# A change to a kernel

A Trainium2 kernel in raw Bass. Each change is traced through the code before it is run; then its result is given, and at the end why.

## The inputs

The reference program's inputs, by name, type and shape:

~~~text
L0_attn_x: float32 [1, 2048, 128]
L0_attn_ln_g: float32 [128]
L0_attn_ln_b: float32 [128]
L0_attn_w1_w: float32 [128, 128]
L0_attn_w1_b: float32 [128]
L0_attn_v1_w: float32 [128, 128]
L0_attn_v1_b: float32 [128]
L0_attn_w2_w: float32 [128, 128]
L0_attn_w2_b: float32 [128]
L0_attn_conv_w: float32 [128, 1, 3]
L0_attn_A_log: float32 [128, 16]
L0_attn_D_skip: float32 [128]
L0_attn_W_dt: float32 [128, 128]
L0_attn_b_dt: float32 [128]
L0_attn_W_B: float32 [128, 16]
L0_attn_W_C: float32 [128, 16]
L0_ffn_Wr: float32 [128, 8]
L0_ffn_br: float32 [8]
L0_ffn_W1: float32 [8, 128, 512]
L0_ffn_b1: float32 [8, 512]
L0_ffn_W2: float32 [8, 512, 128]
L0_ffn_b2: float32 [8, 128]
L0_c: float32 [1, 128]
L0_wmod: float32 [128, 768]
L1_attn_Wq: float32 [128, 128]
L1_attn_bq: float32 [128]
L1_attn_Wk: float32 [128, 128]
L1_attn_bk: float32 [128]
L1_attn_Wv: float32 [128, 128]
L1_attn_bv: float32 [128]
L1_attn_Wo: float32 [128, 128]
L1_attn_bo: float32 [128]
L1_ffn_router_w: float32 [8, 128]
L1_ffn_w1: float32 [8, 128, 512]
L1_ffn_w2: float32 [8, 512, 128]
L1_c: float32 [1, 128]
L1_wmod: float32 [128, 768]
~~~

## The kernel

This version passes the check below. Parts that the changes do not touch are left out, as marked.

~~~python
from contextlib import ExitStack
import numpy as np
import concourse.bass as bass
from concourse import mybir
F32 = mybir.dt.float32
BF16 = mybir.dt.bfloat16
ALU = mybir.AluOpType
ACT = mybir.ActivationFunctionType
AX = mybir.AxisListType
D = 128
L = 2048
C = 512
NC = L // C
TILES = L // 128
# ... lines 15 to 20 stand in the diff
COL = {n: i for i, n in enumerate(COLS)}
A_LOG = len(COLS)
NCOLS = A_LOG + NS
MATS = ["w1", "v1", "w2", "W_dt", "W_BC", "WqT", "WkT", "WvT", "WoT", "ident", "mean", "group", "rotate", "bv_rows"]
MAT = {n: i for i, n in enumerate(MATS)}
SA, CA, GA, SB, CB, GB = range(6)
NE = 8
HC = 4
CAP = 308
REP = 128 // NE
ROUNDS = 8
I32 = mybir.dt.int32
NH = 16
HD = D // NH
UN = 4
KT = TILES
# ... lines 37 to 52 left out
STREAM = maxima_stream()
# ... lines 54 to 58 left out
AHEAD = 2
def build(nc, xT_in, cols_in, mats_in, wmod_in, bcsel_in, router_in, digits_in, cos_in, sin_in, zero_in, spread_in, moe_in, out):
    with ExitStack() as ctx:
# ... lines 62 to 66 left out
        def sem(name):
            return ctx.enter_context(nc.semaphore(name))
        psum = ctx.enter_context(nc.psum_tensor("psum", [128, 8, C], F32))
        def banks(b, n):
            return psum[:, b:b + n, :].rearrange("p b c -> p (b c)")
        cols = sb("cols", [128, NCOLS])
        mats = sb("mats", [128, len(MATS), 128])
        wmod = sb("wmod", [128, 12, 128])
        bcsel_f = sb("bcsel_f", [128, 2 * NS])
        bcsel = sb("bcsel", [128, 2 * NS], BF16)
# ... lines 77 to 91 left out
        def col(name):
            return cols[:, COL[name]:COL[name] + 1]
# ... lines 94 to 108 left out
        thr = {n: sb(f"thr_{n}", [128, 1], I32) for n in ["low", "try", "add"]}
# ... lines 110 to 123 left out
        ssm_scope, ssm_sb = phase()
        x1pad = ssm_sb("x1pad", [128, L + 2])
        conv_a = ssm_sb("conv_a", [128, 2, C])
        conv_b = ssm_sb("conv_b", [128, 2, C])
        vT = ssm_sb("vT", [128, L])
        uT = ssm_sb("uT", [128, L])
        dt_x = ssm_sb("dt_x", [128, L])
        dt_z = ssm_sb("dt_z", [128, L])
        dt_w = ssm_sb("dt_w", [128, L])
        dt_ln = ssm_sb("dt_ln", [128, L])
        conv_y, bc_r1, dt_abs, dt_e, dt_r = h0T, normT, dt_z, dt_z, dt_ln
        dtT = ssm_sb("dtT", [128, L])
        dtuT = ssm_sb("dtuT", [128, L])
        bc_p1 = ssm_sb("bc_p1", [128, L], BF16)
        bc_p2 = ssm_sb("bc_p2", [128, L], BF16)
        bc_parts = ssm_sb("bc_parts", [128, L], BF16)
        expA = ssm_sb("expA", [128, NS])
# ... lines 141 to 147 stand in the diff
        yvT = dt_x
        ssm_scope.close()
        moe_scope, moe_sb = phase()
        gate_eq = moe_sb("gate_eq", [128, L])
        gate_rank = moe_sb("gate_rank", [128, L])
        gate_valid = moe_sb("gate_valid", [128, L])
        gate_bc = moe_sb("gate_bc", [128, 2, L])
        hidden = moe_sb("hidden", [128, 2, HC, C])
        gated = moe_sb("gated", [128, 2, C])
        moe_acc = moe_sb("moe_acc", [128, L])
        moe_scope.close()
        attn_scope, attn_sb = phase()
        qkT = [attn_sb(n, [128, L]) for n in ("qT", "kT")]
        cosT = attn_sb("cosT", [128, L])
        sinT = attn_sb("sinT", [128, L])
        attn_scope.close()
# ... lines 164 to 200 left out
        x1_ps = sem("x1_ps")
        v_ps = sem("v_ps")
        x1_ready = sem("x1_ready")
        v_ready = sem("v_ready")
        pad_ready = sem("pad_ready")
        conv_step = sem("conv_step")
        conv_ready = sem("conv_ready")
        u_ready = sem("u_ready")
        dt_ps = sem("dt_ps")
        bc_ps = sem("bc_ps")
        dt_x_ready = sem("dt_x_ready")
        bc_p1_ready = sem("bc_p1_ready")
        bc_r1_ready = sem("bc_r1_ready")
        bc_p2_ready = sem("bc_p2_ready")
        bc_parts_ready = sem("bc_parts_ready")
        dt_abs_ready = sem("dt_abs_ready")
# ... lines 217 to 231 stand in the diff
        carry_done = sem("carry_done")
        y_added = sem("y_added")
        y_seeded = sem("y_seeded")
        yv_ready = sem("yv_ready")
        w2_ps = sem("w2_ps")
        w2_o_ready = sem("w2_o_ready")
        thr_count_done = sem("thr_count_done")
        qk_ps, qk_raw, rot_ps = sem("qk_ps"), sem("qk_raw"), sem("rot_ps")
        tables_in = sem("tables_in")
        cos_ready, sin_ready, roped = sem("cos_ready"), sem("sin_ready"), sem("roped")
        hi_ready, rest_ready, mid_ready, lo_ready = (sem(n) for n in ("hi_ready", "rest_ready", "mid_ready", "lo_ready"))
        parts_stored = sem("parts_stored")
        stack_step, stacks_clear = sem("stack_step"), sem("stacks_clear")
        stack_in = [sem(f"stack_in{u}") for u in range(UN)]
        av_ps, v_pad, v_all_ready, v_head_ready = sem("av_ps"), sem("v_pad"), sem("v_all_ready"), sem("v_head_ready")
        s1_ps, s1_read, row_copied, max_step, max_parts_ready = (sem(n) for n in ("s1_ps", "s1_read", "row_copied", "max_step", "max_parts_ready"))
# ... lines 248 to 260 left out
        def ln_steps(first, count, *parts):
            for s in range(NC * first, NC * (first + count) + 3):
                for part, behind in parts:
                    if NC * first <= s - behind < NC * (first + count):
                        part(s - behind)
        def c_bank(hf, k):
            return 2 if k == 0 else (6, 4)[hf]
        def chunk(t, c):
            return t[:, c * C:(c + 1) * C]
        def half(t, hf):
            return t[:, hf * HALF:(hf + 1) * HALF]
        @block.sync
        def _(sp):
            sp.dma_start(cols[:], cols_in).then_inc(params_in, 16)
# ... lines 275 to 280 left out
            def moe(layer):
                m = ms[layer]
                w1_in, w2_in = moe_in[layer][:2]
                def weights(e, k):
                    at = bass.ds(e, 1)
                    sp.dma_start(w1s[:, k, :], w1_in[at].rearrange("o p f -> (o p) f")).then_inc(m["weights_in"][k], 16)
                    sp.dma_start(w2s[:, k, :, :], w2_in[at].rearrange("o p c d -> (o p) c d")).then_inc(m["weights_in"][k], 16)
                    if layer == 0:
                        b1_in, b2_in = moe_in[layer][2:]
                        sp.dma_start(b1s[:, k, :], b1_in[at].rearrange("o p c -> (o p) c")).then_inc(m["weights_in"][k], 16)
                        sp.dma_start(b2s[:, k, :], b2_in[at].rearrange("o p c -> (o p) c")).then_inc(m["weights_in"][k], 16)
                def gates(e, k):
                    sp.dma_start(gate_bc[:, k, :], gates_dram[layer][bass.ds(e, 1)].rearrange("o t -> (o t)").partition_broadcast(128)).then_inc(m["gates_in"][k], 16)
# ... lines 294 to 304 left out
                with sp.Fori(1, NE // 2) as i:
# ... lines 306 to 309 left out
            def attention():
# ... lines 311 to 314 left out
                for hf in range(2):
                    sp.wait_ge(lo_ready, 4 * hf + 4)
                    sp.wait_ge(mid_ready, 4 * hf + 4)
                    for j in range(2):
                        at = slice(hf * HALF, (hf + 1) * HALF)
                        sp.dma_start(parts_dram[j][:, :, at], qk_parts[j][:, :, at]).then_inc(parts_stored, 16)
                sp.wait_ge(parts_stored, 64)
                sp.wait_ge(stacks_clear, 1)
                def stack(h, u):
                    rows = bass.ds(h * HD, HD)
# ... lines 325 to 337 left out
                with sp.Fori(0, NH // UN - 1) as i:
                    for u in range(UN):
                        h = i * UN + u
                        sp.wait_ge(o_copied, h + 2)
                        store(u, sums_dram[bass.ds(h, 1)].rearrange("o j t -> (o j) t"), lambda j: o_dram[bass.ds(h * HD, HD), j, :])
                        sp.wait_ge(s2_ps, h * 2 * KT + 2 * KT)
                        stack(h + UN, u)
                for u in range(UN):
# ... lines 346 to 352 left out
                    at = slice(h * HD, (h + 1) * HD)
                    store(u, sums[at, :], lambda j: attnT[at, j * C:(j + 1) * C])
# ... lines 355 to 361 left out
        def _(pe):
# ... lines 363 to 370 left out
            def layer_norms(first, *sources):
                def mean(n):
# ... lines 373 to 377 left out
                    if k > first:
                        pe.wait_ge(ln_xc_ready, n - NC + 1)
                    mm(psum[:, c, :], mat("mean"), chunk(sources[k - first], c), start=True, stop=True).then_inc(ln_mean_ready, 1)
                def var(n):
                    c = n % NC
                    pe.wait_ge(ln_sq_ready, n + 1)
                    if n // NC > first:
# ... lines 385 to 396 left out
                ln_steps(first, len(sources), (var, 2), (spread_rstd, 3), (mean, 0))
            def ssm_inputs():
                for c in range(NC):
                    pe.wait_ge(normed_ready, c + 1)
                    mm(psum[:, c, :], mat("w1"), chunk(normT, c), start=True, stop=True).then_inc(x1_ps, 1)
                    mm(psum[:, 4 + c, :], mat("v1"), chunk(normT, c), start=True, stop=True).then_inc(v_ps, 1)
                for c in range(NC):
                    pe.wait_ge(x1_ready, c + 1)
                    pe.wait_ge(v_ready, c + 1)
                    pe.wait_ge(u_ready, c + 1)
                    mm(psum[:, c, :], mat("W_dt"), chunk(uT, c), start=True, stop=True).then_inc(dt_ps, 1)
                    mm(psum[:, 4 + c, :], mat("W_BC"), chunk(uT, c), start=True, stop=True).then_inc(bc_ps, 1)
            def ssm_scan():
                def spread(bank, hf, column, done):
                    for j in range(2):
                        at = hf * HALF + j * C
# ... lines 413 to 420 stand in the diff
                    spread(c_bank(hf, k), hf, column + NS, c_bc_ready)
                def add_y(hf, n, slot, last):
                    pe.wait_ge(g_ready, n + 3)
                    for j in range(2):
                        i = mm(psum[:, 4 + 2 * hf + j, :], mat("ident"), ssm_g[:, slot, j * C:(j + 1) * C],
# ... lines 426 to 461 stand in the diff
                    if c == 0:
                        pe.wait_ge(g_ready, 2 * NS + 2)
                    mm(psum[:, c, :], mat("w2"), chunk(yvT, c), start=True, stop=True).then_inc(w2_ps, 1)
            def route(layer, done):
                m = ms[layer]
                pe.wait_ge(router_loaded, 32)
                for t in range(TILES):
                    if t % TPC == 0:
                        pe.wait_ge(normed_ready, done + t // TPC + 1)
                    i = mm(psum[:, 4, t * NE:(t + 1) * NE], normT[:, t * 128:(t + 1) * 128], router_w[layer],
                           start=True, stop=True)
                i.then_inc(m["logits_ready"], 1)
                pe.wait_ge(m["wide_ready"], 1)
                pe.wait_ge(ln_xn_ready, done + 2 * NC)
                for t in range(TILES):
                    i = mm(psum[:, t // TPC, (t % TPC) * 128:(t % TPC + 1) * 128],
                           ln_xc[:, t * 128:(t + 1) * 128], mat("ident"), start=True, stop=True)
                i.then_inc(m["rep_ps"], 1)
                if layer == 0:
                    with pe.Fori(0, ROUNDS) as r:
                        pe.wait_ge(m["thr_step"], r * 6 + 3)
                        mm(psum[:, 5, 0:1], mat("group"), thr_f["keep"][:], start=True, stop=True).then_inc(m["thr_counted"], 1)
            def experts(layer):
                m = ms[layer]
                pe.wait_ge(m["rep_ready"], 1)
                pe.sem_inc(m["out_ps"], 2)
# ... lines 488 to 503 left out
                def pair(i, last=False):
                    for q in range(2 * NC):
                        if q + 1 < 2 * NC:
                            up(i, (q + 1) // NC, (q + 1) % NC)
                        elif not last:
# ... lines 509 to 511 left out
                with pe.Fori(0, NE // 2 - 1) as i:
                    pair(i)
                pair(NE // 2 - 1, last=True)
# ... lines 515 to 537 left out
            def attention():
                pe.wait_ge(v_all_ready, TILES)
                pe.wait_ge(sin_ready, 2 * NC)
                pe.sem_inc(pv_done, 4)
# ... lines 542 to 563 left out
                def scores(h, u, t):
# ... lines 565 to 568 left out
                    for j in range(2):
                        at = b * HALF + j * C
                        i = mm(psum[:, 2 * b + j, :], k_stack[:, u, kt * 128:(kt + 1) * 128], q_stack[:, u, at:at + C], start=True, stop=True)
# ... lines 572 to 606 left out
                with pe.Fori(0, NH // UN - 1) as i:
# ... lines 608 to 611 left out
            def attention_out():
                pe.wait_ge(inv_ready, 1)
                pe.wait_ge(p_ready, 2 + 2 * KT * NH)
                for i in range(HD):
                    j = mm(banks(0, 4)[:, i * SPAN:(i + 1) * SPAN], spread_sums[:, i, :], sums[:], start=True, stop=True)
# ... lines 617 to 625 left out
            ssm_inputs()
# ... lines 627 to 639 left out
        def _(act):
            f = nc.scalar.activation
            def modulation():
                act.dma_start(wmod[:], wmod_in).then_inc(wmod_loaded, 16)
                act.wait_ge(params_in, 48)
                f(silu_c[:], cols[:, COL["c0"]:COL["c0"] + 2], ACT.Silu).then_inc(silu_c_ready, 1)
            def layer_norms(first, *results):
# ... lines 647 to 652 left out
                def std(n):
# ... lines 654 to 657 left out
                    f(ln_std[:, c % 2, :], psum[:, 4 + c, 0:TPC], ACT.Sqrt, bias=eps_col[:]).then_inc(ln_std_ready, 1)
                def scaled(n):
                    c = n % NC
                    dst, scale, bias, ready = results[n // NC - first]
                    if n == 0:
                        act.wait_ge(mod_ready, 2)
                    act.wait_ge(ln_xn_ready, n + 1)
                    f(chunk(dst, c), ln_xn[:, c % 2, :], ACT.Identity, scale=scale, bias=bias).then_inc(ready, 1)
                ln_steps(first, len(results), (square, 1), (std, 2), (scaled, 3))
            def ssm_inputs():
                for c in range(NC):
                    act.wait_ge(x1_ps, c + 1)
                    f(x1pad[:, 1 + c * C:1 + (c + 1) * C], psum[:, c, :], ACT.Identity,
                      bias=col("w1_b")).then_inc(x1_ready, 1)
                    act.wait_ge(v_ps, c + 1)
                    f(chunk(vT, c), psum[:, 4 + c, :], ACT.Silu, bias=col("v1_b")).then_inc(v_ready, 1)
# ... lines 674 to 708 stand in the diff
                    act.wait_ge(w2_ps, c + 1)
                    if c >= 2:
                        act.wait_ge(ln_in_ready, NC + c - 1)
                    f(proj_o[:, c % 2, :], psum[:, c, :], ACT.Identity, bias=gated_w2b[:],
                      scale=modc(0, GA)).then_inc(w2_o_ready, 1)
            def route(layer):
                m = ms[layer]
                act.wait_ge(m["route_step"], 3)
                f(rt["prob"][:], rt["logit"][:], ACT.Exp).then_inc(m["exp_ready"], 1)
                act.wait_ge(m["rep_ps"], 1)
                f(gates_rep[:], banks(0, 4), ACT.Identity).then_inc(m["rep_ready"], 1)
            def experts(layer):
                m = ms[layer]
                act.sem_inc(m["hid_ready"], HC)
                with act.Fori(0, NE // 2) as i:
                    for k in range(2):
                        for tb in range(NC):
                            n = i * 2 * NC + (k * NC + tb)
                            act.wait_ge(m["out_ps"], n + 1)
                            for hc in range(HC):
                                act.wait_ge(m["hid_ps"], n * HC + (hc + 1))
                                if layer == 0:
                                    i_ = f(hidden[:, tb % 2, hc, :], psum[:, hc, :], ACT.Silu, bias=b1s[:, k, hc:hc + 1])
# ... lines 732 to 734 left out
            def attention_inputs():
                def raw(m):
                    c, j = m // 2, m % 2
                    act.wait_ge(qk_ps, m + 1)
                    f(chunk(qkT[j], c), psum[:, 4 + j, :], ACT.Identity, bias=col(("bq", "bk")[j])).then_inc(qk_raw, 1)
                def hi(m):
                    c, j = m // 2, m % 2
                    act.wait_ge(roped, m + 1)
                    f(chunk(qk_parts[j][:, 0, :], c), chunk(qkT[j], c), ACT.Identity).then_inc(hi_ready, 1)
                def mid(m):
                    c, j = m // 2, m % 2
                    act.wait_ge(rest_ready, m + 1)
                    f(chunk(qk_parts[j][:, 1, :], c), qk_rest[:, m % 2, :], ACT.Identity).then_inc(mid_ready, 1)
# ... lines 748 to 756 left out
            def attention():
                act.sem_inc(p_ready, 2)
                act.sem_inc(o_copied, 1)
                for k in range(2):
                    act.sem_inc(o_stored[k], 16 * STORES)
                def row(hs, u, p):
                    act.wait_ge(s1_ps, hs * SN + (p + 1))
                    x = STREAM[p][2]
                    f(q_stack[0:SHIFT, u, x * C:(x + 1) * C], psum[0:SHIFT, 4 + p % RING, :], ACT.Identity).then_inc(row_copied, 1)
                def head(h, u, turn, following=True):
                    for t in range(2 * KT):
# ... lines 768 to 771 left out
                        f(probs[:, kt % 4, b * HALF:(b + 1) * HALF], banks(2 * b, 2), ACT.Exp, scale=SCALE).then_inc(p_ready, 1)
                        for p in range(SN):
                            at = 2 * (STREAM[p][0] - AHEAD) + (1 if STREAM[p][0] == KT else 2)
                            if following and STREAM[p][1] == "row" and t == at:
# ... lines 776 to 778 left out
                    f(o_sb[:, u % 2, :], psum[:, 7, :], ACT.Identity).then_inc(o_copied, 1)
                act.sem_inc(row_copied, ROWS)
# ... lines 781 to 783 left out
                with act.Fori(0, NH // UN - 1) as i:
# ... lines 785 to 788 left out
            def attention_out():
                for c in range(NC):
# ... lines 791 to 793 left out
                    f(proj_o[:, c % 2, :], psum[:, 4 + c, :], ACT.Identity, bias=gated_bo[:],
                      scale=modc(1, GA)).then_inc(wo_o_ready, 1)
            modulation()
            layer_norms(0, (h0T, modc(0, CA), modc(0, SA), ln_in_ready), (normT, col("ln_g"), col("ln_b"), normed_ready))
            ssm_inputs()
            ssm_scan()
            ssm_out()
            layer_norms(2, (normT, modc(0, CB), modc(0, SB), normed_ready))
            route(0)
            experts(0)
            layer_norms(3, (normT, modc(1, CA), modc(1, SA), normed_ready))
            attention_inputs()
            attention()
            attention_out()
            layer_norms(4, (normT, modc(1, CB), modc(1, SB), normed_ready))
            route(1)
            experts(1)
# ... lines 811 to 825 stand in the diff
                pool.wait_ge(ln_in_ready, 2 * NC * (layer + 1))
                g.memset(moe_acc[:], 0.0).then_inc(m["acc_done"], 1)
                with pool.Fori(0, NE // 2) as i:
                    for k in range(2):
                        for tb in range(NC):
                            n = i * 2 * NC + (k * NC + tb)
                            pool.wait_ge(m["out_gated"], n + 3)
                            pool.wait_ge(m["acc_done"], n + 2)
                            g.tensor_tensor(chunk(moe_acc, tb), chunk(moe_acc, tb), gated[:, tb % 2, :],
                                            ALU.add).then_inc(m["acc_done"], 1)
            def attention_inputs():
                pool.wait_ge(ln_in_ready, 3 * NC)
                for t in (q_stack, k_stack):
                    g.memset(t[:], 0.0).then_inc(stack_step, 1)
                pool.wait_ge(stack_step, 2)
                g.memset(k_stack[0:SHIFT], -1.0).then_inc(stacks_clear, 1)
                pool.wait_ge(tables_in, 48)
                for m in range(2 * NC):
                    c, j = m // 2, m % 2
                    pool.wait_ge(qk_raw, m + 1)
                    if m >= 2:
                        pool.wait_ge(roped, m - 1)
                    g.tensor_tensor(rope_cos[:, m % 2, :], chunk(qkT[j], c), chunk(cosT, c), ALU.mult).then_inc(cos_ready, 1)
                g.memset(v_head[:], 0.0).then_inc(v_pad, 1)
                g.memset(v_all[:, :, :, HD:HD + 1], 1.0).then_inc(v_pad, 1)
            def attention():
                pool.wait_ge(v_pad, 2)
                pool.wait_ge(v_all_ready, TILES)
                def head(h, u):
                    g.tensor_copy(v_head[:, u, :, 0:HD + 1], v_all[:, :, bass.ds(h, 1), :].rearrange("p k o d -> p k (o d)")).then_inc(v_head_ready, 1)
                for u in range(UN):
                    head(u, u)
                with pool.Fori(1, NH // UN) as i:
# ... lines 859 to 864 stand in the diff
            attention()
            experts(1)
        @block.vector
        def _(dve):
            v = nc.vector
            def modulation():
                v.memset(eps_col[:], EPS).then_inc(misc_step, 1)
                v.memset(x1pad[:, 0:1], 0.0).then_inc(pad_ready, 1)
                v.memset(x1pad[:, L + 1:L + 2], 0.0).then_inc(pad_ready, 1)
                dve.wait_ge(params_in, 48)
                v.tensor_copy(ident_b[:], mat("ident")).then_inc(misc_step, 1)
                v.tensor_copy(bcsel[:], bcsel_f[:]).then_inc(bcsel_ready, 1)
                v.tensor_scalar(diag_skip[:], mat("ident"), col("D_skip"), None, ALU.mult).then_inc(diag_ready, 1)
                dve.wait_ge(mod_ps_ready, 1)
                v.tensor_copy(mod[:], psum[:, 7, 0:12]).then_inc(mod_step, 1)
                dve.wait_ge(mod_step, 1)
# ... lines 881 to 883 left out
                v.tensor_scalar(scales, scales, 1.0, None, ALU.add).then_inc(mod_step, 1)
                v.tensor_scalar(sign, gates, 0.0, 2.0, ALU.is_ge, ALU.mult).then_inc(mod_step, 1)
                dve.wait_ge(mod_step, 3)
                v.tensor_scalar(sign, sign, -1.0, None, ALU.add).then_inc(mod_step, 1)
                dve.wait_ge(mod_step, 4)
                v.tensor_tensor(size, gates, sign, ALU.mult).then_inc(mod_step, 1)
                dve.wait_ge(mod_step, 5)
                v.scalar_tensor_tensor(gates, size, 0.25, sign, ALU.max, ALU.mult).then_inc(mod_step, 1)
                dve.wait_ge(mod_step, 6)
                v.tensor_tensor(gated_bo[:], col("bo"), modc(1, GA), ALU.mult).then_inc(mod_ready, 1)
                v.tensor_tensor(gated_w2b[:], col("w2_b"), modc(0, GA), ALU.mult).then_inc(mod_ready, 1)
            def layer_norms(first, *sources):
                def centre(n):
                    c = n % NC
                    dve.wait_ge(ln_mean_ready, n + 1)
                    if n // NC > first:
                        dve.wait_ge(ln_xn_ready, n - NC + 1)
                    v.tensor_tensor(chunk(ln_xc, c), chunk(sources[n // NC - first], c), psum[:, c, :], ALU.subtract).then_inc(ln_xc_ready, 1)
# ... lines 902 to 907 left out
                def normed(n):
                    c = n % NC
                    dve.wait_ge(ln_bc_ready, n + 1)
                    if n // NC <= 1 and 2 <= n < NC + 2:
                        dve.wait_ge(ln_in_ready, n - 1)
                    elif n >= 2:
                        dve.wait_ge(normed_ready, n - 1 - NC)
                    v.tensor_tensor(ln_xn[:, c % 2, :], chunk(ln_xc, c), psum[:, 4 + c, :], ALU.mult).then_inc(ln_xn_ready, 1)
                ln_steps(first, len(sources), (normed, 3), (centre, 0), (rstd, 2))
            def ssm_inputs():
                dve.wait_ge(pad_ready, 2)
                for c in range(NC):
                    s, at = c % 2, c * C
                    dve.wait_ge(x1_ready, min(c + 2, NC))
                    v.tensor_scalar(conv_a[:, s, :], x1pad[:, at:at + C], col("conv0"), None, ALU.mult).then_inc(conv_step, 1)
                    dve.wait_ge(conv_step, 2 * c + 1)
                    v.scalar_tensor_tensor(conv_b[:, s, :], x1pad[:, at + 1:at + 1 + C], col("conv1"), conv_a[:, s, :],
                                           ALU.mult, ALU.add).then_inc(conv_step, 1)
# ... lines 926 to 978 stand in the diff
                for c in range(NC):
                    dve.wait_ge(ready, c + 1)
                    v.tensor_tensor(chunk(xT, c), chunk(xT, c), proj_o[:, c % 2, :], ALU.add).then_inc(ln_in_ready, 1)
            def route(layer):
                m = ms[layer]
                steps = [0]
                def step(i):
                    steps[0] += 1
                    i.then_inc(m["route_step"], 1)
                    dve.wait_ge(m["route_step"], steps[0])
                def wide(t):
                    return t[:].unsqueeze(2).to_broadcast([128, TILES, NE])
                def each(t):
                    return t.unsqueeze(1).to_broadcast([128, TILES, NE])
                logits = psum[:, 4, 0:TILES * NE].rearrange("p (t e) -> p t e", e=NE)
                dve.wait_ge(m["logits_ready"], 1)
                if layer == 0:
                    step(v.tensor_tensor(rt["logit"][:], logits, each(router_b), ALU.add))
# ... lines 997 to 999 left out
                step(v.tensor_tensor(rt["logit"][:], rt["logit"][:], wide(rs["max"]), ALU.subtract))
                dve.wait_ge(m["exp_ready"], 1)
                step(v.tensor_reduce(rs["sum"][:], rt["prob"][:], AX.X, ALU.add))
                step(v.reciprocal(rs["inv"][:], rs["sum"][:]))
                step(v.tensor_tensor(rt["prob"][:], rt["prob"][:], wide(rs["inv"]), ALU.mult))
                def best(src, top, out):
                    step(v.tensor_reduce(rs[top][:], rt[src][:], AX.X, ALU.max))
                    step(v.tensor_tensor(rt["eq"][:], rt[src][:], wide(rs[top]), ALU.is_equal))
                    step(v.tensor_tensor(rt["eq"][:], rt["eq"][:], each(expert_no), ALU.mult))
# ... lines 1009 to 1011 left out
                step(v.scalar_tensor_tensor(rt["rest"][:], rt["best1"][:], -4.0, rt["prob"][:], ALU.mult, ALU.add))
                best("rest", "top2", "best2")
                step(v.tensor_tensor(rt["best1"][:], rt["best1"][:], rt["best2"][:], ALU.add))
                step(v.tensor_tensor(rt["gate"][:], rt["best1"][:], rt["prob"][:], ALU.mult))
                if layer == 1:
                    step(v.tensor_tensor(rs["sum"][:], rs["top1"][:], rs["top2"][:], ALU.add))
                    step(v.reciprocal(rs["inv"][:], rs["sum"][:]))
                    step(v.tensor_tensor(rt["gate"][:], rt["gate"][:], wide(rs["inv"]), ALU.mult))
                v.tensor_copy(gate_wide, rt["gate"][:].unsqueeze(3).to_broadcast([128, TILES, NE, REP])).then_inc(m["wide_ready"], 1)
            def keep_capacity():
# ... lines 1022 to 1024 left out
                with dve.Fori(0, ROUNDS) as r:
                    at = bass.ds(r, 1)
                    dve.wait_ge(m["thr_step"], r * 6 + 1)
                    v.tensor_tensor(thr["try"][:], thr["low"][:], digits[:, at], ALU.bitwise_or).then_inc(m["thr_step"], 1)
                    dve.wait_ge(m["thr_step"], r * 6 + 2)
                    v.tensor_scalar(gate_eq[:], gates_rep[:], thr["try"][:].bitcast(F32), None, ALU.is_ge,
                                    ALU.add, accum_out=thr_f["count"][:]).then_inc(thr_count_done, 1)
# ... lines 1032 to 1034 left out
                    v.tensor_scalar(thr["add"][:], psum[:, 5, 0:1], -1.0, digit_size[:, at], ALU.add, ALU.mult).then_inc(m["thr_step"], 1)
                    dve.wait_ge(m["thr_step"], r * 6 + 4)
                    v.tensor_tensor(thr["low"][:], thr["low"][:], thr["add"][:], ALU.bitwise_or).then_inc(m["thr_step"], 3)
# ... lines 1038 to 1044 left out
                step(v.tensor_scalar(gate_eq[:], gates_rep[:], low, None, ALU.is_gt, ALU.add, accum_out=thr_f["count"][:]))
                step(v.tensor_scalar(thr_f["quota"][:], thr_f["count"][:], -1.0, float(CAP), ALU.mult, ALU.add))
                step(v.tensor_scalar(gate_eq[:], gates_rep[:], low, None, ALU.is_equal))
                step(v.tensor_tensor_scan(gate_rank[:], gate_eq[:], gate_eq[:], 0.0, ALU.add, ALU.max))
                step(v.scalar_tensor_tensor(gate_eq[:], gate_rank[:], thr_f["quota"][:], gate_eq[:], ALU.is_le, ALU.mult))
                step(v.scalar_tensor_tensor(gate_eq[:], gates_rep[:], low, gate_eq[:], ALU.is_gt, ALU.add))
                v.tensor_tensor(gate_valid[:], gates_rep[:], gate_eq[:], ALU.mult).then_inc(m["gates_final"], 1)
            def experts(layer):
                m = ms[layer]
                dve.sem_inc(m["out_gated"], 2)
                with dve.Fori(0, NE // 2) as i:
                    for k in range(2):
                        dve.wait_ge(m["gates_in"][k], (i + 1) * 16)
                        for tb in range(NC):
# ... lines 1059 to 1062 left out
                            if layer == 0:
                                j = v.scalar_tensor_tensor(o, a, b2s[:, k, :], g, ALU.add, ALU.mult)
                            else:
                                j = v.tensor_tensor(o, a, g, ALU.mult)
                            j.then_inc(m["out_gated"], 1)
                for c in range(NC):
                    dve.wait_ge(m["acc_done"], 2 + NE * NC - (NC - 1 - c))
                    v.scalar_tensor_tensor(chunk(xT, c), chunk(moe_acc, c), modc(layer, GB), chunk(xT, c),
                                           ALU.mult, ALU.add).then_inc(ln_in_ready, 1)
            def attention_inputs():
                dve.wait_ge(tables_in, 48)
                def rope(m):
                    c, j = m // 2, m % 2
                    dve.wait_ge(rot_ps, m + 1)
                    v.tensor_tensor(rope_sin[:, m % 2, :], psum[:, 6 + j, :], chunk(sinT, c), ALU.mult).then_inc(sin_ready, 1)
                    dve.wait_ge(sin_ready, m + 1)
                    dve.wait_ge(cos_ready, m + 1)
                    v.tensor_tensor(chunk(qkT[j], c), rope_cos[:, m % 2, :], rope_sin[:, m % 2, :], ALU.add).then_inc(roped, 1)
                def rest(m):
# ... lines 1082 to 1086 left out
                    v.tensor_tensor(qk_rest[:, m % 2, :], chunk(qkT[j], c), chunk(qk_parts[j][:, 0, :], c), ALU.subtract).then_inc(rest_ready, 1)
                def low(m):
# ... lines 1089 to 1091 left out
                    v.tensor_tensor(chunk(qk_parts[j][:, 2, :], c), qk_rest[:, m % 2, :], chunk(qk_parts[j][:, 1, :], c), ALU.subtract).then_inc(lo_ready, 1)
# ... lines 1093 to 1101 left out
                for t in range(TILES):
                    dve.wait_ge(av_ps, TPC * (t // TPC) + TPC)
                    src = psum[:, t // TPC, (t % TPC) * 128:(t % TPC + 1) * 128].rearrange("p (h d) -> p h d", h=NH)
                    v.tensor_tensor(v_all[:, t, :, 0:HD], src, bv, ALU.add).then_inc(v_all_ready, 1)
            def attention():
                dve.sem_inc(s1_read, RING)
                def head(hs, u):
                    for p in range(SN):
# ... lines 1110 to 1115 left out
                        if qt % 4 == 3 and c == NC - 1:
# ... lines 1117 to 1122 left out
                            v.tensor_tensor(max_parts[:, g, :, 1], row_max[:, g, :], max_parts[:, g, :, 0], ALU.subtract).then_inc(max_parts_ready, 1)
                with dve.Fori(0, NH // UN) as i:
# ... lines 1125 to 1130 left out
                for c in range(NC):
                    dve.wait_ge(inv_ps, c + 1)
                    v.tensor_tensor(chunk(attnT, c), chunk(attnT, c), psum[:, c, :], ALU.mult).then_inc(attn_ready, 1)
            modulation()
            dve.sem_inc(y_added, 2)
            layer_norms(0, xT, h0T)
            ssm_inputs()
# ... lines 1138 to 1150 left out
def kernel(**inputs):
# ... lines 1152 to 1161 left out
    vectors = {
        "ln_g": g["L0_attn_ln_g"], "ln_b": g["L0_attn_ln_b"], "w1_b": g["L0_attn_w1_b"], "v1_b": g["L0_attn_v1_b"],
        "w2_b": g["L0_attn_w2_b"], "b_dt": g["L0_attn_b_dt"], "D_skip": g["L0_attn_D_skip"],
# ... lines 1165 to 1169 left out
    cols = np.concatenate([np.stack([vectors[n] for n in COLS], 1), g["L0_attn_A_log"]], 1)
# ... lines 1171 to 1183 left out
    spread = ((p[:, :, None] % HD == np.arange(HD)[None, :, None]) & (p[:, :, None] // HD == np.arange(128) // HD)).astype(np.float32)
# ... lines 1185 to 1189 left out
    arrays = {"xT_in": g["L0_attn_x"][0].T, "cols_in": cols, "mats_in": mats, "wmod_in": wmod, "bcsel_in": bcsel,
              "router_in": router, "digits_in": digit.astype(np.int32),
              "cos_in": np.cos(angles), "sin_in": np.sin(angles), "zero_in": np.zeros((SHIFT, L // 2), np.float32),
              "spread_in": spread}
# ... lines 1194 to 1208 left out
~~~

## The check

Each version is built for the chip and then run in the instruction-level simulator with its race detector on. The run must end, and the outputs must be finite and agree with the reference within bounds. A version can fail by a data race, a semaphore race, a deadlock, NaN or inf, wrong values, a read of memory that it has not written, or a refusal by the build. The simulator fills memory that was never written with NaN and refuses most reads of bytes that still belong to an earlier tile. The race detector takes semaphore waits and drains, with what follows from them, as order. Queue order serves between TensorE's matmuls and transposes, except in the row-tile case below; on another engine it does not order a compute instruction's write after an earlier compute instruction's read, whatever the distance. It also counts as data races, when nothing orders them, two engines on one PSUM bank and 32-partition quadrant, reads included; two matmuls from different row tiles of one tiling mode into one bank and quadrant; and two Pool instructions in which different Q7 cores both read or both write the same 16 partitions, the cores being counted from each operand's start partition. A wait on an engine's compute instruction covers its earlier compute instructions. Most reads of SBUF or PSUM bytes last written under another tensor's name are refused, padding included.

## Change 1, to the kernel above

~~~diff
--- before.py
+++ after.py
@@ -15,6 +15,7 @@
 TPC = C // 128
 HALF = L // 2
 NS = 16
+UNS = 4
 EPS = 1e-5
 COLS = ["ln_g", "ln_b", "w1_b", "v1_b", "w2_b", "b_dt", "D_skip", "conv0", "conv1", "conv2",
         "c0", "c1", "bq", "bk", "bo", "part1", "part2"]
@@ -141,7 +142,8 @@
         negA = ssm_sb("negA", [128, NS])
         ssm_dA = ssm_sb("ssm_dA", [128, 2, HALF])
         ssm_b = dt_z[:].rearrange("p (k t) -> p k t", k=2)
-        ssm_dBu = ssm_sb("ssm_dBu", [128, 2, HALF])
+        ssm_dBu_even = dt_w[:, :HALF]
+        ssm_dBu_odd = dt_ln[:].rearrange("p (k t) -> p k t", k=2)
         ssm_h = ssm_sb("ssm_h", [128, 2, HALF])
         ssm_g = ssm_sb("ssm_g", [128, 2, HALF])
         ssm_carry = ssm_sb("ssm_carry", [128, NS])
@@ -217,15 +219,16 @@
         dt_z_ready = sem("dt_z_ready")
         dt_w_ready = sem("dt_w_ready")
         dt_ln_ready = sem("dt_ln_ready")
-        dt_step = sem("dt_step")
+        dt_e_ready = sem("dt_e_ready")
+        dt_r_ready = sem("dt_r_ready")
         dt_ready = sem("dt_ready")
         dtu_ready = sem("dtu_ready")
         expA_ready = sem("expA_ready")
         negA_ready = sem("negA_ready")
         b_bc_ready = sem("b_bc_ready")
         c_bc_ready = sem("c_bc_ready")
-        b_bc_used = sem("b_bc_used")
-        dBu_ready = sem("dBu_ready")
+        b_copied = sem("b_copied")
+        dBu_even, dBu_odd = sem("dBu_even"), sem("dBu_odd")
         g_ready = sem("g_ready")
         dA_ready = sem("dA_ready")
         scan_done = sem("scan_done")
@@ -413,8 +416,11 @@
                         i = mm(psum[:, bank + j, :], bcsel[:, bass.ds(column, 1)].to_broadcast([128, 128]),
                                bc_parts[:, at:at + C], start=True, stop=True)
                     i.then_inc(done, 1)
-                def spread_b(hf, n, column):
-                    pe.wait_ge(b_bc_used, n + 1)
+                def spread_b(hf, n, k, nth, column):
+                    if k % 2:
+                        pe.wait_ge(dBu_even, nth + 1)
+                    else:
+                        pe.wait_ge(b_copied, nth)
                     spread(0, hf, column, b_bc_ready)
                 def spread_c(hf, n, k, column):
                     pe.wait_ge(g_ready, n + 1)
@@ -426,36 +432,38 @@
                                start=False, stop=last, skip_group_check=True)
                     i.then_inc(y_added, 1)
                 def state(hf, i, k, first=False, last=False):
-                    n = i * 2 + (hf * NS + k)
-                    column = i * 2 + k
-                    spread_c(hf, n, k, column)
+                    n = i * UNS + (hf * NS + k)
+                    nth = i * (UNS // 2) + (hf * NS // 2 + k // 2)
+                    column = i * UNS + k
+                    spread_c(hf, n, k % 2, column)
                     if not last:
-                        spread_b(hf, n + 1, column + 1)
+                        spread_b(hf, n + 1, k + 1, nth + k % 2, column + 1)
                     elif hf == 0:
-                        spread_b(1, n + 1, 0)
+                        spread_b(1, n + 1, 0, nth + 1, 0)
                     if not first:
-                        add_y(hf, n - 1, 1 - k, False)
+                        add_y(hf, n - 1, (k + 1) % 2, False)
                     if last:
-                        add_y(hf, n, k, True)
+                        add_y(hf, n, k % 2, True)
                 pe.wait_ge(bc_parts_ready, 2)
                 pe.wait_ge(dt_x_ready, 2)
+                pe.wait_ge(dt_abs_ready, 2)
                 pe.wait_ge(bcsel_ready, 1)
                 pe.wait_ge(diag_ready, 1)
-                spread_b(0, 0, 0)
+                spread(0, 0, 0, b_bc_ready)
                 for hf in range(2):
                     for j in range(2):
                         i = mm(psum[:, 4 + 2 * hf + j, :], diag_skip[:], chunk(uT, 2 * hf + j),
                                start=True, stop=False, skip_group_check=True)
                     i.then_inc(y_seeded, 1)
-                    state(hf, 0, 0, first=True)
-                    if hf:
-                        pe.wait_ge(yv_ready, 1)
-                    state(hf, 0, 1)
-                    with pe.Fori(1, NS // 2 - 1) as i:
-                        for k in range(2):
+                    for k in range(UNS):
+                        if hf and k == 1:
+                            pe.wait_ge(yv_ready, 1)
+                        state(hf, 0, k, first=k == 0)
+                    with pe.Fori(1, NS // UNS - 1) as i:
+                        for k in range(UNS):
                             state(hf, i, k)
-                    state(hf, NS // 2 - 1, 0)
-                    state(hf, NS // 2 - 1, 1, last=True)
+                    for k in range(UNS):
+                        state(hf, NS // UNS - 1, k, last=k == UNS - 1)
             def ssm_out():
                 for c in range(NC):
                     pe.wait_ge(yv_ready, c // 2 + 1)
@@ -674,35 +682,33 @@
                 for c in range(NC):
                     act.wait_ge(conv_ready, c + 1)
                     f(chunk(uT, c), chunk(conv_y, c), ACT.Silu).then_inc(u_ready, 1)
-                f(expA[:], cols[:, A_LOG:A_LOG + NS], ACT.Exp).then_inc(expA_ready, 1)
                 for hf in range(2):
                     act.wait_ge(dt_ps, 2 * hf + 2)
-                    f(half(dt_x, hf), banks(2 * hf, 2), ACT.Identity, bias=col("b_dt")).then_inc(dt_x_ready, 1)
-                    act.wait_ge(dt_x_ready, hf + 1)
-                    f(half(dt_abs, hf), half(dt_x, hf), ACT.Abs).then_inc(dt_abs_ready, 1)
+                    f(half(dt_abs, hf), banks(2 * hf, 2), ACT.Abs, bias=col("b_dt")).then_inc(dt_abs_ready, 1)
                     act.wait_ge(bc_ps, 2 * hf + 2)
                     f(half(bc_p1, hf), banks(4 + 2 * hf, 2), ACT.Identity).then_inc(bc_p1_ready, 1)
+                f(expA[:], cols[:, A_LOG:A_LOG + NS], ACT.Exp).then_inc(expA_ready, 1)
                 for hf in range(2):
                     act.wait_ge(dt_abs_ready, hf + 1)
                     f(half(dt_z, hf), half(dt_abs, hf), ACT.Exp, scale=-1.0).then_inc(dt_z_ready, 1)
-                    act.wait_ge(bc_r1_ready, hf + 1)
-                    f(half(bc_p2, hf), half(bc_r1, hf), ACT.Identity).then_inc(bc_p2_ready, 1)
                 for hf in range(2):
                     act.wait_ge(dt_w_ready, hf + 1)
                     f(half(dt_ln, hf), half(dt_w, hf), ACT.Ln).then_inc(dt_ln_ready, 1)
+                    f(half(dt_x, hf), banks(2 * hf, 2), ACT.Relu, bias=col("b_dt")).then_inc(dt_x_ready, 1)
             def ssm_scan():
                 act.wait_ge(negA_ready, 1)
                 for hf in range(2):
                     act.wait_ge(dt_ready, hf + 1)
-                    with act.Fori(0, NS // 2) as i:
-                        for k in range(2):
-                            n = i * 2 + (hf * NS + k)
-                            act.wait_ge(b_bc_ready, n + 1)
-                            act.wait_ge(dBu_ready, n + 1)
-                            f(ssm_b[:, k, :], banks(0, 2), ACT.Identity).then_inc(b_bc_used, 1)
+                    with act.Fori(0, NS // UNS) as i:
+                        for k in range(UNS):
+                            n = i * UNS + (hf * NS + k)
+                            if k % 2:
+                                act.wait_ge(b_bc_ready, n + 1)
+                                act.wait_ge(dBu_odd, i * (UNS // 2) + (hf * NS // 2 + k // 2 + 1))
+                                f(ssm_b[:, k // 2, :], banks(0, 2), ACT.Identity).then_inc(b_copied, 1)
                             act.wait_ge(scan_done, n + 1)
-                            f(ssm_dA[:, k, :], half(dtT, hf), ACT.Exp,
-                              scale=negA[:, bass.ds(i * 2 + k, 1)]).then_inc(dA_ready, 1)
+                            f(ssm_dA[:, k % 2, :], half(dtT, hf), ACT.Exp,
+                              scale=negA[:, bass.ds(i * UNS + k, 1)]).then_inc(dA_ready, 1)
             def ssm_out():
                 act.wait_ge(mod_ready, 2)
                 for c in range(NC):
@@ -811,15 +817,20 @@
         @block.gpsimd
         def _(pool):
             g = nc.gpsimd
+            def ssm_inputs():
+                for hf in range(2):
+                    pool.wait_ge(bc_r1_ready, hf + 1)
+                    g.tensor_copy(half(bc_p2, hf), half(bc_r1, hf)).then_inc(bc_p2_ready, 1)
             def ssm_scan():
-                pool.wait_ge(dtu_ready, 2)
                 for hf in range(2):
-                    with pool.Fori(0, NS // 2) as i:
-                        for k in range(2):
-                            n = i * 2 + (hf * NS + k)
-                            pool.wait_ge(b_bc_used, n + 2)
-                            pool.wait_ge(scan_done, n + 1)
-                            g.tensor_tensor(ssm_dBu[:, k, :], half(dtuT, hf), ssm_b[:, k, :], ALU.mult).then_inc(dBu_ready, 1)
+                    pool.wait_ge(dtu_ready, hf + 1)
+                    with pool.Fori(0, NS // UNS) as i:
+                        for k in range(1, UNS, 2):
+                            n = i * UNS + (hf * NS + k)
+                            odd = i * (UNS // 2) + (hf * NS // 2 + k // 2)
+                            pool.wait_ge(b_copied, odd + 1)
+                            pool.wait_ge(scan_done, n + 3)
+                            g.tensor_tensor(ssm_dBu_odd[:, k // 2, :], half(dtuT, hf), ssm_b[:, k // 2, :], ALU.mult).then_inc(dBu_odd, 1)
             def experts(layer):
                 m = ms[layer]
                 pool.sem_inc(m["acc_done"], 1)
@@ -859,6 +870,7 @@
                     for u in range(UN):
                         pool.wait_ge(pv_done, i * (UN * KT) + (KT * (u - UN + 1) + 4))
                         head(i * UN + u, u)
+            ssm_inputs()
             ssm_scan()
             experts(0)
             attention_inputs()
@@ -926,53 +938,64 @@
                     dve.wait_ge(conv_step, 2 * c + 2)
                     v.scalar_tensor_tensor(chunk(conv_y, c), x1pad[:, at + 2:at + 2 + C], col("conv2"), conv_b[:, s, :],
                                            ALU.mult, ALU.add).then_inc(conv_ready, 1)
-                dve.wait_ge(expA_ready, 1)
-                v.tensor_scalar(negA[:], expA[:], -1.0, None, ALU.mult).then_inc(negA_ready, 1)
                 for hf in range(2):
                     dve.wait_ge(bc_p1_ready, hf + 1)
                     v.scalar_tensor_tensor(half(bc_r1, hf), half(bc_p1, hf), col("part1"), banks(4 + 2 * hf, 2),
                                            ALU.mult, ALU.add).then_inc(bc_r1_ready, 1)
+                dve.wait_ge(expA_ready, 1)
+                v.tensor_scalar(negA[:], expA[:], -1.0, None, ALU.mult).then_inc(negA_ready, 1)
                 for hf in range(2):
                     dve.wait_ge(dt_z_ready, hf + 1)
                     v.tensor_scalar(half(dt_w, hf), half(dt_z, hf), 1.0, None, ALU.add).then_inc(dt_w_ready, 1)
+                for hf in range(2):
+                    dve.wait_ge(dt_w_ready, hf + 1)
+                    v.scalar_tensor_tensor(half(dt_e, hf), half(dt_w, hf), 1.0, half(dt_z, hf),
+                                           ALU.subtract, ALU.subtract).then_inc(dt_e_ready, 1)
+                for hf in range(2):
                     dve.wait_ge(bc_p2_ready, hf + 1)
+                    dve.wait_ge(bc_r1_ready, hf + 1)
                     v.scalar_tensor_tensor(half(bc_parts, hf), half(bc_p2, hf), col("part2"), half(bc_r1, hf),
                                            ALU.mult, ALU.add).then_inc(bc_parts_ready, 1)
-                    dve.wait_ge(dt_w_ready, hf + 1)
-                    v.scalar_tensor_tensor(half(dt_e, hf), half(dt_w, hf), 1.0, half(dt_z, hf),
-                                           ALU.subtract, ALU.subtract).then_inc(dt_step, 1)
-                    dve.wait_ge(dt_step, 2 * hf + 1)
+                    dve.wait_ge(dt_e_ready, hf + 1)
                     dve.wait_ge(dt_ln_ready, hf + 1)
-                    v.tensor_tensor(half(dt_r, hf), half(dt_ln, hf), half(dt_e, hf), ALU.subtract).then_inc(dt_step, 1)
-                    dve.wait_ge(dt_step, 2 * hf + 2)
-                    v.scalar_tensor_tensor(half(dtT, hf), half(dt_x, hf), 0.0, half(dt_r, hf),
-                                           ALU.max, ALU.add).then_inc(dt_ready, 1)
+                    v.tensor_tensor(half(dt_r, hf), half(dt_ln, hf), half(dt_e, hf), ALU.subtract).then_inc(dt_r_ready, 1)
+                    dve.wait_ge(dt_r_ready, hf + 1)
+                    dve.wait_ge(dt_x_ready, hf + 1)
+                    v.tensor_tensor(half(dtT, hf), half(dt_x, hf), half(dt_r, hf), ALU.add).then_inc(dt_ready, 1)
                     dve.wait_ge(dt_ready, hf + 1)
                     v.tensor_tensor(half(dtuT, hf), half(dtT, hf), half(uT, hf), ALU.mult).then_inc(dtu_ready, 1)
             def ssm_scan():
                 dve.wait_ge(dtu_ready, 2)
-                dve.sem_inc(b_bc_used, 1)
+                dve.sem_inc(dBu_odd, 2)
                 dve.sem_inc(g_ready, 2)
-                dve.sem_inc(dBu_ready, 2)
                 dve.sem_inc(scan_done, 2)
                 dve.sem_inc(carry_done, 2)
                 for hf in range(2):
-                    with dve.Fori(0, NS // 2) as i:
-                        for k in range(2):
-                            n = i * 2 + (hf * NS + k)
-                            at = bass.ds(i * 2 + k, 1)
+                    with dve.Fori(0, NS // UNS) as i:
+                        for k in range(UNS):
+                            n = i * UNS + (hf * NS + k)
+                            nth = i * (UNS // 2) + (hf * NS // 2 + k // 2)
+                            at = bass.ds(i * UNS + k, 1)
+                            s = k % 2
+                            if k % 2 == 0:
+                                dve.wait_ge(b_bc_ready, n + 1)
+                                dve.wait_ge(scan_done, n + 2)
+                                v.tensor_tensor(ssm_dBu_even, half(dtuT, hf), banks(0, 2), ALU.mult).then_inc(dBu_even, 1)
+                                dve.wait_ge(dBu_even, nth + 1)
+                            else:
+                                dve.wait_ge(dBu_odd, nth + 3)
                             dve.wait_ge(dA_ready, n + 1)
-                            dve.wait_ge(dBu_ready, n + 3)
                             dve.wait_ge(g_ready, n + 1)
                             dve.wait_ge(carry_done, n + 1)
-                            v.tensor_tensor_scan(ssm_h[:, k, :], ssm_dA[:, k, :], ssm_dBu[:, k, :],
+                            v.tensor_tensor_scan(ssm_h[:, s, :], ssm_dA[:, s, :],
+                                                 ssm_dBu_odd[:, k // 2, :] if k % 2 else ssm_dBu_even,
                                                  ssm_carry[:, at] if hf else 0.0,
                                                  ALU.mult, ALU.add).then_inc(scan_done, 1)
                             dve.wait_ge(c_bc_ready, n + 1)
                             dve.wait_ge(scan_done, n + 3)
                             dve.wait_ge(y_added, n + 1)
-                            v.tensor_tensor(ssm_g[:, k, :], ssm_h[:, k, :], banks(c_bank(hf, k), 2), ALU.mult).then_inc(g_ready, 1)
-                            v.tensor_copy(ssm_carry[:, at], ssm_h[:, k, HALF - 1:HALF]).then_inc(carry_done, 1)
+                            v.tensor_tensor(ssm_g[:, s, :], ssm_h[:, s, :], banks(c_bank(hf, s), 2), ALU.mult).then_inc(g_ready, 1)
+                            v.tensor_copy(ssm_carry[:, at], ssm_h[:, s, HALF - 1:HALF]).then_inc(carry_done, 1)
                     dve.wait_ge(y_added, 2 + NS * (hf + 1))
                     v.tensor_tensor(half(yvT, hf), banks(4 + 2 * hf, 2), half(vT, hf), ALU.mult).then_inc(yv_ready, 1)
             def residual(ready, base):
~~~

### Trace

Step 1. Hunks in diff order.
- Constants: `UNS = 4` is new, so each scan loop covers four states per trip.
- Buffers: the tensor `ssm_dBu` goes. `ssm_dBu_even` is the first half of `dt_w`; `ssm_dBu_odd` is a two-slot view of `dt_ln`. `ssm_b` stays a two-slot view of `dt_z`.
- Semaphores: `dt_step` splits into `dt_e_ready` and `dt_r_ready`; `b_bc_used` becomes `b_copied`; `dBu_ready` becomes `dBu_even` and `dBu_odd`.
- PE: `spread_b` waits on `dBu_even` or `b_copied`, writing banks 0 and 1. The `state` indices change; the first spread has no wait of its own; a wait on `dt_abs_ready` is added.
- ACT inputs: Abs reads PSUM directly, Relu reads PSUM later into `dt_x`, and the `bc_p2` copy leaves.
- ACT scan: B is copied only for odd k; `ssm_dA` keeps two slots.
- Pool: new `ssm_inputs` with the `bc_p2` copy; the scan multiplies only odd states.
- DVE: inputs are reordered; even states are multiplied by DVE from banks 0 and 1, and seed increments change.

Step 2. Input part, PSUM. ACT reads banks 0 to 3 twice: `f(half(dt_abs, hf), banks(2 * hf, 2), ACT.Abs, ...)` and later the Relu. Can PE overwrite them between? PE's first scan write to bank 0 follows `pe.wait_ge(dt_x_ready, 2)` and `pe.wait_ge(dt_abs_ready, 2)`, so both reads are complete. DVE reads banks 4 to 7 for `bc_r1` after `bc_p1_ready` for the same half, while ACT has moved to banks 2 and 3 or to 6 and 7. No bank is shared at one time. The seed into banks 4 and 5 follows `bc_parts_ready` 2, which DVE reaches after `bc_r1_ready` 2.

Step 3. Input part, SBUF. `dt_abs`, `dt_z` and `dt_e` share bytes. The in-place Exp waits for `dt_abs_ready`. DVE writes `dt_e` after `dt_w_ready`, which covers the earlier read of `dt_z`. `dt_r` overwrites `dt_ln` after `dt_ln_ready` and `dt_e_ready`. The `dtT` add waits for `dt_r_ready` and `dt_x_ready`. Each of these reads stands behind a wait.

Step 4. Pool's new copy `g.tensor_copy(half(bc_p2, hf), half(bc_r1, hf))` has both operands in SBUF (`bc_r1` is `normT`), so the rule that GpSimd cannot touch PSUM is respected. It waits on `bc_r1_ready`, and DVE waits on `bc_p2_ready` before it reads.

Step 5. Aliases at scan entry. DVE first writes `ssm_dBu_even` over `dt_w[:, :HALF]`. Earlier readers are ACT's Ln, awaited by `dt_ln_ready`, and DVE's `dt_e`, awaited by `dt_e_ready`. ACT's first `ssm_b` copy over `dt_z` half 0 follows `dt_ready` 1, after the last read of `dt_e` half 0. The half 1 copy needs `b_bc_ready` 4, far beyond `dtu_ready` 2. These bytes are ordered.

Step 6. Seeds. DVE, after `dtu_ready` 2, does `dve.sem_inc(dBu_odd, 2)`, `dve.sem_inc(scan_done, 2)`, `g_ready` +2 and `carry_done` +2; `y_added` got 2 earlier. So scan_done = 2 + scans completed. DVE's own `dve.wait_ge(scan_done, n + 3)` after scan n agrees: 3 after scan 0. dBu_odd = 2 + Pool products completed.

Step 7. First trip, hf = 0, i = 0, k = 0, n = 0.
- PE: `spread(0, 0, 0, b_bc_ready)` makes b_bc_ready 1. `spread_c` needs g_ready 1, met, and writes banks 2 and 3.
- DVE: needs b_bc_ready 1 and scan_done 2, both met. It multiplies, dBu_even = 1.
- ACT: `scan_done` 1 is met, Exp into dA slot 0, dA_ready 1.
- DVE: scan 0 runs, scan_done = 3. Then c_bc_ready 1 and y_added 1 are met; g_ready = 3, carry_done = 3.
- PE: `spread_b(0, 1, 1, 0, 1)` needs dBu_even 1, met; b_bc_ready = 2.

Step 8. k = 1, n = 1.
- ACT: b_bc_ready 2 and dBu_odd 0 + 0 + 1 = 1 are met; it copies B into `ssm_b` slot 0, b_copied = 1. `scan_done` 2 is met, Exp into slot 1, dA_ready = 2.
- DVE: k is odd, so it executes `dve.wait_ge(dBu_odd, nth + 3)` with nth = 0: it needs 3. The value is 2, so the first Pool product must finish.
- Pool: n = 1, odd = 0. `pool.wait_ge(dtu_ready, 1)` and `pool.wait_ge(b_copied, 1)` are met. Next comes `pool.wait_ge(scan_done, n + 3)`, which asks for 4.

Question: who raises scan_done to 4? Its value is 3 after scan 0. The fourth unit is the increment of scan 1, which DVE issues only after dBu_odd reaches 3. That increment is on Pool's multiply, which stands behind this wait. Each waits on the other.

Step 9. Can another engine break the cycle? The printed increments of `scan_done` are the seed of 2 and one per scan. Those of `dBu_odd` are the seed of 2 and one per Pool product. ACT only waits on them. A larger unseen seed is not compatible with the printed meaning: ACT's `scan_done` n + 1 for n = 2 asks for 3, exactly scan 0 finished before dA slot 0 is reused. For the two-slot odd buffer, reuse at n concerns scan n - 4, which is scan_done n - 1; the printed n + 3 instead names the scan that consumes this very product.

Step 10. The others at the stall. ACT finishes the n = 2 Exp (scan_done 3) and waits at n = 3 for b_bc_ready 4. PE does state 1: spread_c for n = 1 into banks 6 and 7 (g_ready 2), `spread_b` for n = 2 with b_copied 1, and add_y for 0 with g_ready 3. In state 2 it spreads C with g_ready 3, then stops at `spread_b` for n = 3, which needs dBu_even 2. DVE never gets there. No queue reaches a further increment of either semaphore.

Step 11. Remaining places, briefly. A middle trip, i = 1, k = 1: n = 5, Pool asks for scan_done 8, which is scan 5 itself. The last of hf = 1, i = 3, k = 3: n = 31 asks for 34, which is scan 31 itself. Every trip has the same circle. Banks 0 and 1 alternate cleanly between DVE (even) and ACT (odd), because `spread_b` waits on `dBu_even` nth + 1 and on `b_copied` nth in turn. The even multiply waits on scan_done n + 2, scan n - 1 and earlier complete, so its single slot is free.

Step 12. Weighing. No race, unwritten read or illegal operand appears in the printed lines before the stall. The circle between Pool's `scan_done` wait of 4 and DVE's `dBu_odd` wait of 3 is met on every schedule at the second state. The forecast is a deadlock.

Verdict before the run: it deadlocks (chance of passing: 2 in 100).

### Result

The version deadlocked.

~~~text
DeadlockException: Deadlock detected!
simulate(): machine quiescent with 34 timeline(s) still parked — deadlock:
  core 0 I-5857: parked on SemWait { wait: SyncWait { sync_type: semaphore, id: 150, ant_name: Some("b_bc_ready"), wait_mode: sem_ge_reg, wait_value: None, wait_reg: Some("Activation_tmp_5853") }, receive_overhead_ns: 4 }
  core 0 I-70: parked on SemWait { wait: SyncWait { sync_type: semaphore, id: 212, ant_name: Some("l0_gates_final"), wait_mode: sem_ge_imm, wait_value: Some(1), wait_reg: None }, receive_overhead_ns: 0 }
  core 0 I-749: parked on SemWait { wait: SyncWait { sync_type: semaphore, id: 153, ant_name: Some("dBu_even"), wait_mode: sem_ge_imm, wait_value: Some(2), wait_reg: None }, receive_overhead_ns: 29 }
  core 0 I-7695: parked on SemWait { wait: SyncWait { sync_type: semaphore, id: 157, ant_name: Some("scan_done"), wait_mode: sem_ge_reg, wait_value: None, wait_reg: Some("Pool_tmp_7692") }, receive_overhead_ns: 35 }
[cut]
~~~

## Trying a fix

Step 8 found it: Pool I-7695 is parked on `scan_done`, needing 4 at n = 1, while I-749 (`dBu_even` 2) and Activation's I-5857 (`b_bc_ready`) starve behind. Pool must wait for an earlier scan; n + 1 names scan n - 2. The message is cut.

~~~diff
--- before.py
+++ after.py
@@ -830,5 +830,5 @@
                             odd = i * (UNS // 2) + (hf * NS // 2 + k // 2)
                             pool.wait_ge(b_copied, odd + 1)
-                            pool.wait_ge(scan_done, n + 3)
+                            pool.wait_ge(scan_done, n + 1)
                             g.tensor_tensor(ssm_dBu_odd[:, k // 2, :], half(dtuT, hf), ssm_b[:, k // 2, :], ALU.mult).then_inc(dBu_odd, 1)
             def experts(layer):
~~~

At n = 1 Pool now needs 2, which the seed supplies, so the product can raise `dBu_odd` to 3 and free scan 1. Slot reuse needs only scan n - 4, and n + 1 covers it. The even multiply already waits for scan n - 2 before `b_copied` can advance, so no new circle forms. The remaining risk is a race that the stall hid in the aliased buffers or in left-out lines; the counts through both halves agree. Chance of passing: 90 in 100.

The patched version passed the check.

The run confirms that the circle was the only fault that this check finds; the patched version was not run on a chip. The patch cures it. Slot reuse alone would allow n - 1, but n + 1 adds no order: `b_copied` at `odd + 1` already follows the even multiply of state n - 1, which waits for scan n - 2. No part of the change is given up, and the printed lines show no other place to mend.

## Why change 1 failed

The rule comes from the code: a wait can pass only if the increments that bring the semaphore to its value do not themselves depend on that wait. Before the change the multiply stood behind `pool.wait_ge(scan_done, n + 1)`, which asked for scan n - 2, the last reader of its slot and an earlier scan than the product's consumer.

A chip would hang too: the debugging page of the Trainium skill names unsatisfiable semaphore waits as a cause of hangs.

The trace in hindsight. The forecast was right. Step 8 decided it, and step 9 ruled out another increment. Step 10 put PE at `dBu_even` 2, as the message prints, and ACT at `b_bc_ready`, whose register value the message does not show. Pool's value of 4 is not shown either, and DVE's wait on `dBu_odd` is not in the printed part of the message; both follow from the printed code.

Step 5 leaves out Pool's write over `dt_ln`. The code orders it: in the patched version Pool's first `scan_done` wait, for 2, needs DVE's seed, which follows `dve.wait_ge(dtu_ready, 2)`.

To carry over. When a producer's slot-reuse wait is rewritten for a new unroll and slot count, work out which consumer step its value names, with the seed counted. Unless another wait already orders the write after the last reader of the old slot contents, as `b_copied` does here, it must be no earlier than that reader (the repair names scan n - 2, two later than the reader, scan n - 4). In every case it must be earlier than the step that consumes the product about to be written.
